# Side-job schedule of the attention phase: the tiles at which the previous step's second-half attention-times-value jobs run

A Trainium2 kernel in raw Bass, reviewed for correctness before it was run.

## The reference

~~~python
import numpy as np
import jax
import jax.numpy as jnp
def _softmax(x, axis=-1):
    return jax.nn.softmax(x, axis=axis)
def _gelu(x):
    return jax.nn.gelu(x, approximate=True)
def _silu(x):
    return jax.nn.silu(x)
def _sigmoid(x):
    return jax.nn.sigmoid(x)
def _layernorm(x, axis=-1, eps=1e-05):
    m = jnp.mean(x, axis=axis, keepdims=True)
    v = jnp.var(x, axis=axis, keepdims=True)
    return (x - m) / jnp.sqrt(v + eps)
def _scatter_add(tgt, idx, src, axis=0):
    return tgt.at[idx].add(src)
def _segment_sum(src, seg, n):
    return jax.ops.segment_sum(src, seg, n)
kernel_name = 'mk_hybrid_d1_jaxref_r8_ffb089'
def setup_inputs(seed: int=0):
    np.random.seed(seed)
    _w = jnp.asarray
    def _L0_attn_a_setup():
        import jax, jax.numpy as jnp
        import numpy as np
        DEPTH, DIM, H, DH, MKV, TOPK = (2, 128, 16, 64, 32, 64)
        INNER = H * DH
        FFD = 4 * DIM
        SCALE = DH ** (-0.5)
        EPS = 1e-05
        def layer_norm(x, g, b):
            mu = x.mean(-1, keepdims=True)
            var = ((x - mu) ** 2).mean(-1, keepdims=True)
            return (x - mu) * jax.lax.rsqrt(var + EPS) * g + b
        def attn_block(x, wq, wk, wv, mk, mv, pre, post, wo, bo):
            b, n, _ = x.shape
            q = (x @ wq).reshape(b, n, H, DH).transpose(0, 2, 1, 3)
            k = (x @ wk).reshape(b, n, H, DH).transpose(0, 2, 1, 3)
            v = (x @ wv).reshape(b, n, H, DH).transpose(0, 2, 1, 3)
            mk_b = jnp.broadcast_to(mk[None], (b, H, MKV, DH))
            mv_b = jnp.broadcast_to(mv[None], (b, H, MKV, DH))
            k = jnp.concatenate([mk_b, k], axis=2)
            v = jnp.concatenate([mv_b, v], axis=2)
            dots = jnp.einsum('bhid,bhjd->bhij', q, k) * SCALE
            dots = jnp.einsum('bhij,hk->bkij', dots, pre)
            neg = -jnp.finfo(dots.dtype).max
            j = n + MKV
            causal = jnp.arange(n)[:, None] + MKV < jnp.arange(j)[None, :]
            dots = jnp.where(causal[None, None], neg, dots)
            vk = jax.lax.top_k(dots, TOPK)[0][..., -1:]
            dots = jnp.where(dots < vk, neg, dots)
            attn = jax.nn.softmax(dots, axis=-1)
            attn = jnp.einsum('bhij,hk->bkij', attn, post)
            out = jnp.einsum('bhij,bhjd->bhid', attn, v)
            out = out.transpose(0, 2, 1, 3).reshape(b, n, INNER)
            return out @ wo + bo
        def ff_block(x, w1, b1, w2, b2):
            return jax.nn.gelu(x @ w1 + b1, approximate=False) @ w2 + b2
        key = jax.random.key(seed)
        ks = jax.random.split(key, 16)
        s = 0.02
        inp = {'x': jax.random.normal(ks[0], (4, 128, DIM), jnp.float32), 'ln1_g': jnp.ones((DEPTH, DIM), jnp.float32), 'ln1_b': jnp.zeros((DEPTH, DIM), jnp.float32), 'wq': jax.random.normal(ks[1], (DEPTH, DIM, INNER), jnp.float32) * s, 'wk': jax.random.normal(ks[2], (DEPTH, DIM, INNER), jnp.float32) * s, 'wv': jax.random.normal(ks[3], (DEPTH, DIM, INNER), jnp.float32) * s, 'mem_k': jax.random.normal(ks[4], (DEPTH, H, MKV, DH), jnp.float32), 'mem_v': jax.random.normal(ks[5], (DEPTH, H, MKV, DH), jnp.float32), 'pre_proj': jax.random.normal(ks[6], (DEPTH, H, H), jnp.float32), 'post_proj': jax.random.normal(ks[7], (DEPTH, H, H), jnp.float32), 'wo': jax.random.normal(ks[8], (DEPTH, INNER, DIM), jnp.float32) * s, 'bo': jnp.zeros((DEPTH, DIM), jnp.float32), 'ln2_g': jnp.ones((DEPTH, DIM), jnp.float32), 'ln2_b': jnp.zeros((DEPTH, DIM), jnp.float32), 'w1': jax.random.normal(ks[9], (DEPTH, DIM, FFD), jnp.float32) * s, 'b1': jnp.zeros((DEPTH, FFD), jnp.float32), 'w2': jax.random.normal(ks[10], (DEPTH, FFD, DIM), jnp.float32) * s, 'b2': jnp.zeros((DEPTH, DIM), jnp.float32)}
        return inp
    _L0_attn_a_in = _L0_attn_a_setup()
    def _L0_attn_b_setup():
        import jax, jax.numpy as jnp
        import numpy as np
        N_HEADS = 16
        def _heads(x, h):
            B, T, D = x.shape
            return x.reshape(B, T, h, D // h).transpose(0, 2, 1, 3)
        def _reference_tuple_inner(x, Wq, Wk, Wv, Wo, Wg, bg):
            h = N_HEADS
            q = _heads(x @ Wq.T, h)
            k = _heads(x @ Wk.T, h)
            v = _heads(x @ Wv.T, h)
            g = _heads(jax.nn.sigmoid(x @ Wg.T + bg), h)
            qf = jax.nn.softplus(q) * (g + 1e-06)
            kf = jax.nn.softplus(k)
            kv = kf[..., :, None] * v[..., None, :]
            kv_cum = jnp.cumsum(kv, axis=2)
            z_cum = jnp.cumsum(kf, axis=2)
            num = jnp.einsum('bhtd,bhtde->bhte', qf, kv_cum)
            den = jnp.einsum('bhtd,bhtd->bht', qf, z_cum) + 1e-06
            out = num / den[..., None]
            B, _, T, dh = out.shape
            out = out.transpose(0, 2, 1, 3).reshape(B, T, h * dh)
            out = out @ Wo.T
            return (out, kv_cum[:, :, -1], z_cum[:, :, -1])
        key = jax.random.key(seed)
        B, T, D = (1, 256, 128)
        ks = jax.random.split(key, 7)
        s = 0.02
        return {'x': jax.random.normal(ks[0], (B, T, D), jnp.float32), 'Wq': jax.random.normal(ks[1], (D, D), jnp.float32) * s, 'Wk': jax.random.normal(ks[2], (D, D), jnp.float32) * s, 'Wv': jax.random.normal(ks[3], (D, D), jnp.float32) * s, 'Wo': jax.random.normal(ks[4], (D, D), jnp.float32) * s, 'Wg': jax.random.normal(ks[5], (D, D), jnp.float32) * s, 'bg': jax.random.normal(ks[6], (D,), jnp.float32) * s}
    _L0_attn_b_in = _L0_attn_b_setup()
    def _L0_ffn_setup():
        import jax, jax.numpy as jnp
        import numpy as np
        DIM = 128
        NUM_EXPERTS = 8
        HIDDEN = 512
        CAP_FACTOR = 2.0
        B, S = (4, 256)
        key = jax.random.key(seed)
        ks = jax.random.split(key, 6)
        scale_r = 1.0 / np.sqrt(DIM)
        scale_1 = 1.0 / np.sqrt(DIM)
        scale_2 = 1.0 / np.sqrt(HIDDEN)
        return {'x': jax.random.normal(ks[0], (B, S, DIM), dtype=jnp.float32), 'router_w': jax.random.uniform(ks[1], (NUM_EXPERTS, DIM), jnp.float32, -scale_r, scale_r), 'w1': jax.random.uniform(ks[2], (NUM_EXPERTS, DIM, HIDDEN), jnp.float32, -scale_1, scale_1), 'b1': jax.random.uniform(ks[3], (NUM_EXPERTS, HIDDEN), jnp.float32, -scale_1, scale_1), 'w2': jax.random.uniform(ks[4], (NUM_EXPERTS, HIDDEN, DIM), jnp.float32, -scale_2, scale_2), 'b2': jax.random.uniform(ks[5], (NUM_EXPERTS, DIM), jnp.float32, -scale_2, scale_2)}
    _L0_ffn_in = _L0_ffn_setup()
    _d = {'L0_attn_a_x': _L0_attn_a_in['x'], 'L0_attn_a_ln1_g': _L0_attn_a_in['ln1_g'], 'L0_attn_a_ln1_b': _L0_attn_a_in['ln1_b'], 'L0_attn_a_wq': _L0_attn_a_in['wq'], 'L0_attn_a_wk': _L0_attn_a_in['wk'], 'L0_attn_a_wv': _L0_attn_a_in['wv'], 'L0_attn_a_mem_k': _L0_attn_a_in['mem_k'], 'L0_attn_a_mem_v': _L0_attn_a_in['mem_v'], 'L0_attn_a_pre_proj': _L0_attn_a_in['pre_proj'], 'L0_attn_a_post_proj': _L0_attn_a_in['post_proj'], 'L0_attn_a_wo': _L0_attn_a_in['wo'], 'L0_attn_a_bo': _L0_attn_a_in['bo'], 'L0_attn_a_ln2_g': _L0_attn_a_in['ln2_g'], 'L0_attn_a_ln2_b': _L0_attn_a_in['ln2_b'], 'L0_attn_a_w1': _L0_attn_a_in['w1'], 'L0_attn_a_b1': _L0_attn_a_in['b1'], 'L0_attn_a_w2': _L0_attn_a_in['w2'], 'L0_attn_a_b2': _L0_attn_a_in['b2'], 'L0_attn_b_Wq': _L0_attn_b_in['Wq'], 'L0_attn_b_Wk': _L0_attn_b_in['Wk'], 'L0_attn_b_Wv': _L0_attn_b_in['Wv'], 'L0_attn_b_Wo': _L0_attn_b_in['Wo'], 'L0_attn_b_Wg': _L0_attn_b_in['Wg'], 'L0_attn_b_bg': _L0_attn_b_in['bg'], 'L0_ffn_router_w': _L0_ffn_in['router_w'], 'L0_ffn_w1': _L0_ffn_in['w1'], 'L0_ffn_b1': _L0_ffn_in['b1'], 'L0_ffn_w2': _L0_ffn_in['w2'], 'L0_ffn_b2': _L0_ffn_in['b2']}
    _x0 = _d['L0_attn_a_x']
    _d['L0_attn_a_x'] = jax.random.normal(jax.random.fold_in(jax.random.key(seed), 1), (16, 256, 128), dtype=_x0.dtype)
    del _x0
    return _d
def reference(L0_attn_a_x, L0_attn_a_ln1_g, L0_attn_a_ln1_b, L0_attn_a_wq, L0_attn_a_wk, L0_attn_a_wv, L0_attn_a_mem_k, L0_attn_a_mem_v, L0_attn_a_pre_proj, L0_attn_a_post_proj, L0_attn_a_wo, L0_attn_a_bo, L0_attn_a_ln2_g, L0_attn_a_ln2_b, L0_attn_a_w1, L0_attn_a_b1, L0_attn_a_w2, L0_attn_a_b2, L0_attn_b_Wq, L0_attn_b_Wk, L0_attn_b_Wv, L0_attn_b_Wo, L0_attn_b_Wg, L0_attn_b_bg, L0_ffn_router_w, L0_ffn_w1, L0_ffn_b1, L0_ffn_w2, L0_ffn_b2):
    def _L0_attn_a_ref(x, ln1_g, ln1_b, wq, wk, wv, mem_k, mem_v, pre_proj, post_proj, wo, bo, ln2_g, ln2_b, w1, b1, w2, b2):
        import jax, jax.numpy as jnp
        import numpy as np
        DEPTH, DIM, H, DH, MKV, TOPK = (2, 128, 16, 64, 32, 64)
        INNER = H * DH
        FFD = 4 * DIM
        SCALE = DH ** (-0.5)
        EPS = 1e-05
        def layer_norm(x, g, b):
            mu = x.mean(-1, keepdims=True)
            var = ((x - mu) ** 2).mean(-1, keepdims=True)
            return (x - mu) * jax.lax.rsqrt(var + EPS) * g + b
        def attn_block(x, wq, wk, wv, mk, mv, pre, post, wo, bo):
            b, n, _ = x.shape
            q = (x @ wq).reshape(b, n, H, DH).transpose(0, 2, 1, 3)
            k = (x @ wk).reshape(b, n, H, DH).transpose(0, 2, 1, 3)
            v = (x @ wv).reshape(b, n, H, DH).transpose(0, 2, 1, 3)
            mk_b = jnp.broadcast_to(mk[None], (b, H, MKV, DH))
            mv_b = jnp.broadcast_to(mv[None], (b, H, MKV, DH))
            k = jnp.concatenate([mk_b, k], axis=2)
            v = jnp.concatenate([mv_b, v], axis=2)
            dots = jnp.einsum('bhid,bhjd->bhij', q, k) * SCALE
            dots = jnp.einsum('bhij,hk->bkij', dots, pre)
            neg = -jnp.finfo(dots.dtype).max
            j = n + MKV
            causal = jnp.arange(n)[:, None] + MKV < jnp.arange(j)[None, :]
            dots = jnp.where(causal[None, None], neg, dots)
            vk = jax.lax.top_k(dots, TOPK)[0][..., -1:]
            dots = jnp.where(dots < vk, neg, dots)
            attn = jax.nn.softmax(dots, axis=-1)
            attn = jnp.einsum('bhij,hk->bkij', attn, post)
            out = jnp.einsum('bhij,bhjd->bhid', attn, v)
            out = out.transpose(0, 2, 1, 3).reshape(b, n, INNER)
            return out @ wo + bo
        def ff_block(x, w1, b1, w2, b2):
            return jax.nn.gelu(x @ w1 + b1, approximate=False) @ w2 + b2
        for l in range(DEPTH):
            a = attn_block(layer_norm(x, ln1_g[l], ln1_b[l]), wq[l], wk[l], wv[l], mem_k[l], mem_v[l], pre_proj[l], post_proj[l], wo[l], bo[l])
            x = a + x
            f = ff_block(layer_norm(x, ln2_g[l], ln2_b[l]), w1[l], b1[l], w2[l], b2[l])
            x = f + x
        return x
    def _L0_attn_b_ref(x, Wq, Wk, Wv, Wo, Wg, bg):
        import jax, jax.numpy as jnp
        import numpy as np
        N_HEADS = 16
        def _heads(x, h):
            B, T, D = x.shape
            return x.reshape(B, T, h, D // h).transpose(0, 2, 1, 3)
        def _reference_tuple_inner(x, Wq, Wk, Wv, Wo, Wg, bg):
            h = N_HEADS
            q = _heads(x @ Wq.T, h)
            k = _heads(x @ Wk.T, h)
            v = _heads(x @ Wv.T, h)
            g = _heads(jax.nn.sigmoid(x @ Wg.T + bg), h)
            qf = jax.nn.softplus(q) * (g + 1e-06)
            kf = jax.nn.softplus(k)
            kv = kf[..., :, None] * v[..., None, :]
            kv_cum = jnp.cumsum(kv, axis=2)
            z_cum = jnp.cumsum(kf, axis=2)
            num = jnp.einsum('bhtd,bhtde->bhte', qf, kv_cum)
            den = jnp.einsum('bhtd,bhtd->bht', qf, z_cum) + 1e-06
            out = num / den[..., None]
            B, _, T, dh = out.shape
            out = out.transpose(0, 2, 1, 3).reshape(B, T, h * dh)
            out = out @ Wo.T
            return (out, kv_cum[:, :, -1], z_cum[:, :, -1])
        return _reference_tuple_inner(x, Wq, Wk, Wv, Wo, Wg, bg)[0]
    def _L0_ffn_ref(x, router_w, w1, b1, w2, b2):
        import jax, jax.numpy as jnp
        import numpy as np
        DIM = 128
        NUM_EXPERTS = 8
        HIDDEN = 512
        CAP_FACTOR = 2.0
        B, S = (4, 256)
        Bz, Sz, Dz = x.shape
        E = router_w.shape[0]
        capacity = max(1, int(Sz * CAP_FACTOR / E) + 1)
        scores = jax.nn.softmax(jnp.einsum('bsd,ed->bse', x, router_w), axis=-1)
        scores_t = jnp.swapaxes(scores, 1, 2)
        gate_vals, sel_idx = jax.lax.top_k(scores_t, capacity)
        b_idx = jnp.arange(Bz)[:, None, None]
        tokens = x[b_idx, sel_idx]
        h = jnp.einsum('becd,edh->bech', tokens, w1) + b1[None, :, None, :]
        h = jax.nn.gelu(h, approximate=False)
        y = jnp.einsum('bech,ehd->becd', h, w2) + b2[None, :, None, :]
        gated = y * gate_vals[..., None]
        out = jnp.zeros_like(x).at[b_idx, sel_idx].add(gated)
        return out
    x = L0_attn_a_x
    x = x + _L0_attn_a_ref(_layernorm(x, axis=-1), L0_attn_a_ln1_g, L0_attn_a_ln1_b, L0_attn_a_wq, L0_attn_a_wk, L0_attn_a_wv, L0_attn_a_mem_k, L0_attn_a_mem_v, L0_attn_a_pre_proj, L0_attn_a_post_proj, L0_attn_a_wo, L0_attn_a_bo, L0_attn_a_ln2_g, L0_attn_a_ln2_b, L0_attn_a_w1, L0_attn_a_b1, L0_attn_a_w2, L0_attn_a_b2)
    x = x + _L0_ffn_ref(_layernorm(x, axis=-1), L0_ffn_router_w, L0_ffn_w1, L0_ffn_b1, L0_ffn_w2, L0_ffn_b2)
    x = x + _L0_attn_b_ref(_layernorm(x, axis=-1), L0_attn_b_Wq, L0_attn_b_Wk, L0_attn_b_Wv, L0_attn_b_Wo, L0_attn_b_Wg, L0_attn_b_bg)
    x = x + _L0_ffn_ref(_layernorm(x, axis=-1), L0_ffn_router_w, L0_ffn_w1, L0_ffn_b1, L0_ffn_w2, L0_ffn_b2)
    return x
_drawn_inputs = setup_inputs
def setup_inputs(seed=0):
    import zlib
    import numpy as np
    out = dict(_drawn_inputs(seed))
    spreads = {'L0_attn_a_ln1_g': (1.0, 0.2),
     'L0_attn_a_ln1_b': (0.0, 0.1),
     'L0_attn_a_bo': (0.0, 0.1),
     'L0_attn_a_ln2_g': (1.0, 0.6),
     'L0_attn_a_ln2_b': (0.0, 0.8),
     'L0_attn_a_b1': (0.0, 0.401),
     'L0_attn_a_b2': (0.0, 0.1)}
    factors = {'L0_attn_b_Wq': 8.0,
     'L0_attn_b_Wk': 8.0,
     'L0_attn_b_Wv': 8.0,
     'L0_attn_b_Wo': 8.0,
     'L0_attn_b_Wg': 8.0,
     'L0_attn_b_bg': 64.0,
     'L0_ffn_b1': 8.0,
     'L0_ffn_b2': 6.902}
    for name, (base, spread) in spreads.items():
        noise = np.random.default_rng([zlib.crc32(name.encode()), seed]).standard_normal(out[name].shape)
        drawn = base * np.exp(spread * noise) if base else spread * noise
        out[name] = jnp.asarray(drawn.astype(out[name].dtype))
    for name, factor in factors.items():
        out[name] = (out[name] * factor).astype(out[name].dtype)
    return out
~~~

## The kernel before

This version passed the check below.

Parts that the change does not touch are left out, as marked.

~~~python
from contextlib import ExitStack
import concourse.bass as bass
from concourse import mybir
ALU = mybir.AluOpType
ACT = mybir.ActivationFunctionType
F32 = mybir.dt.float32
P = 128
B, T, D = 16, 256, 128
TT = T // P
H, DH, MKV, TOPK = 16, 64, 32, 64
DEPTH = 2
NC_H = H * DH // P
J = MKV + T
FC = 4 * D // P
ROWS = P // H
TILES = T // ROWS
HALF = TILES // TT
STEPS = 4
WI = [MKV + P, J]
EPS = 1e-5
MASKED = -(2.0 ** 126)
TAKEN = -3.0e38
DR, XS, ES = 4, 4, 4
def width(t):
    return ROWS * (t + 1) + MKV
def key_chunks(w):
    return [(j, min(P, w - j)) for j in range(0, w, P)]
class Turns:
    def __init__(self, names, banks):
        self.at = {name: n for n, name in enumerate(names)}
        self.banks = banks
    def bank(self, name):
        return self.at[name] % self.banks
    def full(self, name):
        return self.at[name] // self.banks + 1
    def free(self, name):
        return self.at[name] // self.banks
def wait(eng, sem, value):
    if value > 0:
        eng.wait_ge(sem, value)
def side_plan():
    plan = {t: [] for t in range(TILES)}
    for n in range(4):
        plan[2 + n].append(("av1", n))
    for h in range(H):
        plan[6 + h // 4].append(("dots1", h))
    plan[9].append(("wo1", 0))
    plan[12].append(("turn_ff", 0))
    plan[14] += [("up", 0), ("up", 1)]
    plan[16].append(("down", 0))
    for n in range(4):
        plan[18 + n].append(("av0", n))
    plan[22].append(("wo0", 0))
    plan[22].append(("turn_qkv", 0))
    for c in range(NC_H):
        plan[24 + c // 4].append(("qk", c))
    for h in range(H):
        plan[26 + h // 8].append(("dots0", h))
    for n in range(6):
        plan[28 + n // 2].append(("v", n))
    return plan
ADD_WO1, BRING, ADD_DOWN, STATS_QKV, KMEM, ADD_WO0 = 12, 14, 18, 20, 22, 26
PLAN = side_plan()
FIRST_JOBS = [("turn_qkv", 0)] + [("qk", c) for c in range(NC_H)] + [("dots0", h) for h in range(H)] \
    + [("v", n) for n in range(6)]
LAST_JOBS = [("av1", n) for n in range(4)] + [("wo1", 0), ("turn_ff", 0), ("up", 0), ("up", 1), ("down", 0)]
SIDE_BANKS = 4
def takes_bank(job):
    return not (job[0] in ("av0", "av1") and job[1] % 2)
def side_turns(jobs_of_steps):
    return Turns([(s,) + job for s, jobs in jobs_of_steps for job in jobs if takes_bank(job)], SIDE_BANKS)
def program(nc, a, out):
    with ExitStack() as ctx:
        def sb(name, shape, where=None):
            return (where or ctx).enter_context(nc.sbuf_tensor(name, shape, F32))
        def sem(name):
            return ctx.enter_context(nc.semaphore(name))
        x = sb("x", [P, B + 2, TT * D])
        ident = sb("ident", [P, P])
        minus_half = sb("minus_half", [P, TT])
        ones = sb("ones", [1, P])
        mv = sb("mv", [P, 2, TT, 2])
        bst = sb("bst", [P, TT, 6])
        rstd = sb("rstd", [P, 2, TT])
        shift = sb("shift", [P, 2, TT])
        vare = sb("vare", [P, TT])
        s_load = sem("s_load")
        s_set = sem("s_set")
        s_diag = sem("s_diag")
        s_out = sem("s_out")
        s_tail = sem("s_tail")
        s_mask = sem("s_mask")
        banks = [ctx.enter_context(nc.psum_tensor(f"bank{i}", [P, 512], F32)) for i in range(8)]
        attention(nc, a, x, ident, minus_half, ones, mv, bst, rstd, shift, vare, banks, s_load, s_set, s_diag)
        tail(nc, a, x, ident, minus_half, mv, bst, rstd, vare, banks, s_tail, s_mask)
        with nc.Block() as block:
            @block.sync
            def _(sp):
                sp.dma_start(out.rearrange("b (t p) d -> p b t d", p=P),
                             x[:, 1:B + 1, :].rearrange("p b (t d) -> p b t d", t=TT)).then_inc(s_out, 16)
                sp.wait_ge(s_out, 16)
def attention(nc, a, x, ident, minus_half, ones, mv, bst, rstd, shift, vare, banks, s_load, s_set, s_diag):
    with ExitStack() as ctx:
        def sb(name, shape):
            return ctx.enter_context(nc.sbuf_tensor(name, shape, F32))
        sems = []
        def sem(name):
            s = ctx.enter_context(nc.semaphore(name))
            sems.append(s)
            return s
        wq = sb("wq", [P, DEPTH, H * DH])
        wk = sb("wk", [P, DEPTH, H * DH])
        wv = sb("wv", [P, DEPTH, H * DH])
        wo = sb("wo", [P, DEPTH, NC_H, D])
        w1 = sb("w1", [P, DEPTH, FC * P])
        w2 = sb("w2", [P, DEPTH, FC, D])
        gains = sb("gains", [P, 4, DEPTH])
        b1 = sb("b1", [P, DEPTH, FC])
        bo = sb("bo", [1, DEPTH, D])
        b2 = sb("b2", [1, DEPTH, D])
        pre = sb("pre", [P, DEPTH, P])
        post = sb("post", [P, DEPTH, H * ROWS])
        own = sb("own", [P, ROWS])
        stack = sb("stack", [P, 2, DEPTH, H])
        causal = sb("causal", [P, ROWS])
        z = sb("z", [P, 2, TT * D])
        xh = sb("xh", [P, TT * D])
        xnT = sb("xnT", [P, MKV + T])
        qT = sb("qT", [P, NC_H, T])
        kmem = sb("kmem", [P, DEPTH, NC_H, MKV])
        kT = sb("kT", [P, NC_H, J])
        v = sb("v", [P, 2, 3, H * DH])
        dots = [sb(f"dots{i}", [P, H, WI[i]]) for i in range(TT)]
        gathered = sb("gathered", [P, DR, J])
        mixed = sb("mixed", [P, XS, J])
        left = sb("left", [P, 2, J])
        top = sb("top", [P, XS, TOPK])
        nmax = sb("nmax", [P, XS])
        e = sb("e", [P, ES, J])
        total = sb("total", [P, 2])
        rtotal = sb("rtotal", [P, 2])
        spost = sb("spost", [P, 2, H * ROWS])
        pT = [[sb(f"pT{i}{c}", [n, H, P]) for c, (_, n) in enumerate(key_chunks(WI[i]))] for i in range(TT)]
        oT = sb("oT", [P, NC_H, P])
        gT = sb("gT", [P, FC, T])
        mix_bank, post_bank, side_bank = banks[0:2], banks[2:4], banks[4:8]
        with nc.Block() as block:
            @block.sync
            def _(sp):
                loads = [
                    (x[:, 1:3, :].rearrange("p b (t d) -> p b t d", t=TT),
                     a["x"][0:2].rearrange("b (t p) d -> p b t d", p=P)),
                    (x[:, 3:B + 1, :].rearrange("p b (t d) -> p b t d", t=TT),
                     a["x"][2:B].rearrange("b (t p) d -> p b t d", p=P)),
                    (wq[:, :, :], a["wq"].rearrange("l p n -> p l n")),
                    (wk[:, :, :], a["wk"].rearrange("l p n -> p l n")),
                    (wv[:, :, :], a["wv"].rearrange("l p n -> p l n")),
                    (gains[:, :, :], a["gains"]),
                    (b1[:, :, :], a["b1"]),
                    (bo[:, :, :], a["bo"][None, :, :]),
                    (b2[:, :, :], a["b2"][None, :, :]),
                ]
                for l in range(DEPTH):
                    loads.append((wo[:, l, :, :], a["wo"][l].rearrange("(c p) n -> p c n", p=P)))
                    loads.append((w2[:, l, :, :], a["w2"][l].rearrange("(c p) n -> p c n", p=P)))
                    loads.append((w1[:, l, :], a["w1"][l]))
                    for hh in range(2):
                        loads.append((kmem[hh * DH:(hh + 1) * DH, l, :, :],
                                      a["mem_kT"][l].rearrange("(c hh) d m -> hh d c m", hh=2)[hh]))
                for to, source in loads:
                    sp.dma_start(to, source).then_inc(s_load, 16)
                for n, name in enumerate(("pre", "post")):
                    for i in range(ROWS):
                        sp.dma_start(stack[i * H:(i + 1) * H, n, :, :], a[name].rearrange("l h k -> h l k")) \
                          .then_inc(s_diag, 16)
                sp.wait_ge(s_load, 16 * len(loads))
                sp.wait_ge(s_diag, 16 * 2 * ROWS)
            @block.gpsimd
            def _(pool):
                pool.memset(ident[:, :], 0.0).then_inc(s_set, 1)
                pool.memset(own[:, :], 1.0).then_inc(s_set, 1)
                pool.memset(causal[:, :], 0.0).then_inc(s_set, 1)
                pool.memset(ones[:, :], 1.0).then_inc(s_set, 1)
                pool.memset(minus_half[:, :], -0.5).then_inc(s_set, 1)
                pool.wait_ge(s_set, 3)
                pool.affine_select(out=ident[:, :], in_=ident[:, :], compare_op=ALU.not_equal, fill=1.0, base=0,
                                   pattern=[[-1, P]], channel_multiplier=1).then_inc(s_set, 1)
                pool.affine_select(out=causal[:, :], in_=causal[:, :], compare_op=ALU.is_ge, fill=MASKED, base=0,
                                   pattern=[[-H, ROWS]], channel_multiplier=1).then_inc(s_set, 1)
                pool.affine_select(out=own[:, :], in_=own[:, :], compare_op=ALU.is_ge, fill=0.0, base=0,
                                   pattern=[[-H, ROWS]], channel_multiplier=1).then_inc(s_set, 1)
                pool.wait_ge(s_set, 8)
                pool.affine_select(out=own[:, :], in_=own[:, :], compare_op=ALU.is_ge, fill=0.0, base=H - 1,
                                   pattern=[[H, ROWS]], channel_multiplier=-1).then_inc(s_set, 1)
            @block.vector
            def _(dve):
                for buf in (z[:, :, :], xnT[:, 0:MKV], x[:, 0, :], x[:, B + 1, :], v[:, :, :, :]):
                    dve.memset(buf, 0.0)
                for half in pT:
                    for chunk in half:
                        dve.memset(chunk[:, :, :], 0.0)
                dve.wait_ge(s_set, 9)
                dve.wait_ge(s_diag, 16 * 2 * ROWS)
                for l in range(DEPTH):
                    dve.tensor_tensor(pre[:, l, :].rearrange("p (i k) -> p i k", i=ROWS),
                                      stack[:, 0, l, None, :].broadcast_to([P, ROWS, H]),
                                      own[:, :, None].broadcast_to([P, ROWS, H]), ALU.mult)
                    dve.tensor_tensor(post[:, l, :].rearrange("p (k i) -> p k i", i=ROWS),
                                      stack[:, 1, l, :, None].broadcast_to([P, H, ROWS]),
                                      own[:, None, :].broadcast_to([P, H, ROWS]), ALU.mult)
        s_gath = [sem(f"s_gath{i}") for i in range(DR)]
        s_vmem = sem("s_vmem")
        s_kmem = sem("s_kmem")
        s_mix = sem("s_mix")
        s_x = sem("s_x")
        s_masked = sem("s_masked")
        s_max = sem("s_max")
        s_dve = sem("s_dve")
        s_nmax = sem("s_nmax")
        s_e = sem("s_e")
        s_r = sem("s_r")
        s_spost = sem("s_spost")
        s_post = sem("s_post")
        s_p = sem("s_p")
        s_full = [sem(f"s_full{i}") for i in range(SIDE_BANKS)]
        s_free = [sem(f"s_free{i}") for i in range(SIDE_BANKS)]
        s_xin = sem("s_xin")
        s_stats = sem("s_stats")
        s_pool = sem("s_pool")
        s_norm = sem("s_norm")
        def run(jobs_of_steps, ln_order, tiles, x_done, x_new):
            turns = Turns([(s,) + job for s, jobs in jobs_of_steps for job in jobs if takes_bank(job)], SIDE_BANKS)
            now = {s: (s % STEPS) // 2 for s, _ in jobs_of_steps}
            done = {s: ((s - 1) % STEPS) // 2 for s, _ in jobs_of_steps}
            coming = {s: ((s + 1) % STEPS) // 2 for s, _ in jobs_of_steps}
            def acquire(pe, s, job):
                b = turns.bank((s,) + job)
                wait(pe, s_free[b], turns.free((s,) + job))
                return side_bank[b], s_full[b]
            def filled(eng, s, job):
                b = turns.bank((s,) + job)
                eng.wait_ge(s_full[b], turns.full((s,) + job))
                return side_bank[b], s_free[b]
            def emptied(eng, s, job):
# ... lines 245 to 330 left out
            def pe_side(pe, s, name, n):
                if name == "dots1":
                    pe_dots(pe, s, 1, n)
                elif name == "dots0":
                    pe_dots(pe, s, 0, n)
                elif name == "av1":
                    pe_av(pe, s, 1, n, (s - 1) % 2)
                elif name == "av0":
# ... lines 339 to 368 left out
            def act_side(act, s, name, n):
                if name in ("wo0", "wo1", "down") or not takes_bank((name, n + 1)) and n % 2 == 0:
                    return
                if name in ("av0", "av1"):
                    bank, free = filled(act, s, (name, n - 1))
                    act.copy(oT[:, 2 * (n - 1):2 * (n - 1) + 4, :].rearrange("p c i -> p (c i)"), bank[:, :]) \
# ... lines 375 to 661 left out
EXPERTS, HIDDEN = 8, 512
CAPACITY = int(T * 2.0 / EXPERTS) + 1
HC = HIDDEN // P
GROUP = 4
LH, LD = 16, D // 16
LV = LD + 1
ROWG = 4
LEPS = 1e-6
class Tail:
    def __init__(self, nc, ctx, x, ident, minus_half, mv, bst, rstd, vare):
        self.nc, self.x, self.ident, self.minus_half = nc, x, ident, minus_half
        self.mv, self.bst, self.rstd, self.vare = mv, bst, rstd, vare
        self.xh = ctx.enter_context(nc.sbuf_tensor("xh2", [P, 2, TT * D], F32))
        self.xnT = ctx.enter_context(nc.sbuf_tensor("xnT2", [P, 2, T], F32))
        names = ("s_agg", "s_stat", "s_vare", "s_rstd", "s_tok", "s_turned", "s_xnT")
        self.sems = [ctx.enter_context(nc.semaphore(name)) for name in names]
# ... lines 678 to 723 left out
class Experts:
    def __init__(self, nc, a, ctx):
        def sb(name, shape):
            return ctx.enter_context(nc.sbuf_tensor(name, shape, F32))
# ... lines 728 to 733 left out
        for n in range(EXPERTS):
            self.loads.append((self.w1[:, n, :], a["ew1"][n]))
            self.loads.append((self.w2[:, n, :, :], a["ew2"][n].rearrange("(c p) n -> p c n", p=P)))
        self.xall = sb("xall", [P, B, T])
        self.score = sb("score", [P, TT, B, EXPERTS])
# ... lines 739 to 757 left out
        self.sem = {name: ctx.enter_context(nc.semaphore("e" + name)) for name in names}
# ... lines 759 to 979 left out
class Linear:
    def __init__(self, nc, a, ctx):
        def sb(name, shape):
            return ctx.enter_context(nc.sbuf_tensor(name, shape, F32))
        self.wT = sb("lwT", [P, 5, D])
        self.nbg = sb("nbg", [P, 1])
        self.loads = [(self.wT[:, n, :], a[name]) for n, name in enumerate(("lq", "lk", "lg", "lv", "lo"))]
        self.loads.append((self.nbg[:, :], a["lbg"]))
        self.head = sb("lhead", [P, LH])
        self.fourth = sb("lfourth", [P, ROWG])
# ... lines 990 to 1004 left out
        self.sem = {name: ctx.enter_context(nc.semaphore("l" + name)) for name in names}
# ... lines 1006 to 1212 left out
def kernel(**inputs):
# ... lines 1214 to 1235 left out
    for name, value in laid.items():
        arrays[f"in_{name}"] = value
        args[name] = nc.dram_tensor(f"in_{name}", value.shape, _mybir.dt.from_np(value.dtype), kind="ExternalInput").ap()
    out = nc.dram_tensor("out", (B, T, D), _mybir.dt.float32, kind="ExternalOutput").ap()
# ... lines 1240 to 1242 left out
~~~

## The change

Each step spreads side work (value products, dots, output projection, feed-forward, next projections) over the 32 tiles of the main softmax pipeline. The change moves the four `av1` jobs, which finish the previous step's second query half, from tiles 2..5 to tiles 4..7. This gives the tail of the previous step's pipeline two more tiles to deliver `pT[1]` before TensorE consumes it. The results still reach `oT` before `wo1` at tile 9.

~~~diff
--- before.py
+++ after.py
@@ -40,9 +40,9 @@
         eng.wait_ge(sem, value)
 def side_plan():
     plan = {t: [] for t in range(TILES)}
     for n in range(4):
-        plan[2 + n].append(("av1", n))
+        plan[4 + n].append(("av1", n))
     for h in range(H):
         plan[6 + h // 4].append(("dots1", h))
     plan[9].append(("wo1", 0))
     plan[12].append(("turn_ff", 0))
~~~

## The check

The check is the build for the chip, then a run in the instruction-level simulator with its race detector on. The run must end, and the outputs must be finite and agree with the reference within bounds. The ways it can end:

A. it passes
B. a data race: two accesses to the same memory (SBUF, PSUM or DRAM) that nothing orders, a PSUM bank conflict among them
C. a semaphore race: a wait that different increments can meet, or an increment or clear that is not ordered with a wait and can change what the wait sees
D. deadlock or hang: instructions wait on each other for ever, whether the build finds the cycle, the simulator stops, or the run times out
E. NaN or inf turns up in an output or on the way
F. wrong values: finite, but they differ from the reference by more than the check allows
G. a read of memory that was never written or still holds another tile's data, or an access out of bounds
H. the build refuses the kernel: no space, an operand or instruction that the hardware rules do not allow, or a check of the builder such as low-precision accumulation
I. the chip stops the program with an error

## The review, before the run

The change alters only where four jobs sit in `PLAN`. `H=16`, `ROWS=8`, `TILES=32` and `SIDE_BANKS=4`. Shapes, dtypes, numerics and operands are untouched, so the risk lies in ordering and bank turns.

**Data buffers**
- `pT[1]` of step s-1 is read by `av1`. It belongs to the second query half, so tiles 16..31 of step s should be its next writers. Reading at 4..7 instead of 2..5 is later than its producers and well before that overwrite. Safe.
- `v` is double buffered, and `pe_av(pe, s, 1, n, (s - 1) % 2)` picks the old half. The next `v` jobs start at tile 28. Safe.
- `oT` is filled by ACT on the odd `av1` jobs. `wo1` is at tile 9, still after `av1` 3 at tile 7, and `av0` refills `oT` only from tile 18. Safe.
- `dots[1]`, `qT` and `kT` are not touched by `av1`.

**PSUM side banks**
`takes_bank` returns false for odd `av` jobs: `return not (job[0] in ("av0", "av1") and job[1] % 2)`. So `av1` 2 acquires a bank and `av1` 3 fills its other half. ACT skips the even job. On the odd one it calls `filled(act, s, (name, n - 1))` and copies all of `bank[:, :]`, which is 512 columns or four chunks of `oT`. The bank can therefore be freed only after TensorE has executed `av1` 3.

`av1` is appended before `dots1`, so the lists are now:
- `plan[4] = [av1 0]` and `plan[5] = [av1 1]`
- `plan[6] = [av1 2, dots1 0, 1, 2, 3]`
- `plan[7] = [av1 3, dots1 4, 5, 6, 7]`

The bank-taking order is the same as before the change: `av1 0, av1 2, dots1 0, dots1 1, ...`. What moved is `av1` 3, which now follows `dots1` 3 on TensorE. Let `av1` 2 have turn m:

| job | turn | bank |
|---|---|---|
| `av1 2` | m | m % 4 |
| `dots1 0` | m+1 | (m+1) % 4 |
| `dots1 1` | m+2 | (m+2) % 4 |
| `dots1 2` | m+3 | (m+3) % 4 |
| `dots1 3` | m+4 | m % 4 |

`dots1` 3 needs the bank that `av1` 2 still holds. `acquire` does `wait(pe, s_free[b], turns.free(...))` with value (m+4)//4 = m//4 + 1, meaning turn m must have been emptied. Before it, `s_free[b]` can reach only m//4.

The increment for turn m comes from ACT's copy at `av1` 3. That copy waits for `s_full[b]` >= m//4 + 1, which should be signalled by the second half of the pair. TensorE runs its stream in order and stands at `dots1` 3 in tile 6, so it never reaches `av1` 3 in tile 7. TensorE waits for ACT and ACT waits for TensorE.

The conclusion does not depend on m, because the distance is exactly four turns over four banks. In the old plan `av1` 3 ran at tile 5, before any `dots1`. `av0` at 18..21 has nothing between its pairs. `av1` 0 and 1, at tiles 4 and 5, are also clean.

**Could hidden lines rescue it?**
- Signalling `s_full` on the even job would let ACT copy a half-filled bank, and the version that passed would have raced.
- `act_side` returns early only for `wo0`, `wo1`, `down` and even `av` jobs, so `dots1` probably also drains through ACT. ACT would then stand at `dots1` 3 before its own `av1` 3 copy, and early signalling would not help.
- Only an emission loop that runs tile 7's `av1` before tile 6's `dots1` would help, and nothing visible suggests one.

**Other failures first?** The waits gate every bank, so TensorE stops before overwriting anything and no race precedes the stall. Semaphore counts derive from the unchanged turn order. No allocation changes, so the build has nothing new to refuse.

The place that deserves the least trust is `plan[4 + n].append(("av1", n))` together with the `dots1` line below it. The pair of `av1` 2 and 3 now straddles four bank acquisitions.

Chances: A 4%, B 2%, C 1%, D 90%, E 0.5%, F 1%, G 0.5%, H 0.5%, I 0.5%.

Forecast: D

## The result

The version deadlocked.

~~~text
DeadlockException: Deadlock detected!
simulate(): machine quiescent with 48 timeline(s) still parked — deadlock:
  core 0 I-2599: parked on SemWait { wait: SyncWait { sync_type: semaphore, id: 124, ant_name: Some("s_full1"), wait_mode: sem_ge_imm, wait_value: Some(2), wait_reg: None }, receive_overhead_ns: 8 }
  core 0 I-2601: parked on DeviceAcquire { device: Engine { engine: Activation, component: WAIT_STAGE }, role: OTHER, parts: DeviceParts { mask: 65535, mode: 0 } }
  core 0 I-2603: parked on DeviceAcquire { device: Engine { engine: Activation, component: WAIT_STAGE }, role: OTHER, parts: DeviceParts { mask: 65535, mode: 0 } }
  core 0 I-2605: parked on DeviceAcquire { device: Engine { engine: Activation, component: WAIT_STAGE }, role: OTHER, parts: DeviceParts { mask: 65535, mode: 0 } }
  core 0 I-2607: parked on DeviceAcquire { device: Engine { engine: Activation, component: WAIT_STAGE }, role: OTHER, parts: DeviceParts { mask: 65535, mode: 0 } }
  core 0 I-2609: parked on DeviceAcquire { device: Engine { engine: Activation, component: WAIT_STAGE }, role: OTHER, parts: DeviceParts { mask: 65535, mode: 0 } }
  core 0 I-2611: parked on DeviceAcquire { device: Engine { engine: Activation, component: WAIT_STAGE }, role: OTHER, parts: DeviceParts { mask: 65535, mode: 0 } }
  core 0 I-4239: parked on SemWait { wait: SyncWait { sync_type: semaphore, id: 118, ant_name: Some("s_e"), wait_mode: sem_ge_imm, wait_value: Some(9), wait_reg: None }, receive_overhead_ns: 11 }
  core 0 I-440: parked on SemWait { wait: SyncWait { sync_type: semaphore, id: 128, ant_name: Some("s_free1"), wait_mode: sem_ge_imm, wait_value: Some(5), wait_reg: None }, receive_overhead_ns: 0 }
  core 0 I-772: parked on DeviceAcquire { device: Engine { engine: PE, component: WAIT_STAGE }, role: OTHER, parts: DeviceParts { mask: 65535, mode: 0 } }
  core 0 I-772: parked on SemWait { wait: SyncWait { sync_type: semaphore, id: 128, ant_name: Some("s_free1"), wait_mode: sem_ge_imm, wait_value: Some(1), wait_reg: None }, receive_overhead_ns: 29 }
  core 0 I-773: parked on DeviceAcquire { device: Engine { engine: PE, component: WAIT_STAGE }, role: OTHER, parts: DeviceParts { mask: 65535, mode: 0 } }
  core 0 I-774: parked on DeviceAcquire { device: Engine { engine: PE, component: WAIT_STAGE }, role: OTHER, parts: DeviceParts { mask: 65535, mode: 0 } }
  core 0 I-775: parked on DeviceAcquire { device: Engine { engine: PE, component: WAIT_STAGE }, role: OTHER, parts: DeviceParts { mask: 65535, mode: 0 } }
[cut]
~~~

## The repair

A later version passed the same check. Against the failing version:

~~~diff
--- before.py
+++ after.py
@@ -35,37 +35,37 @@
         return self.at[name] // self.banks + 1
     def free(self, name):
         return self.at[name] // self.banks
 def wait(eng, sem, value):
     if value > 0:
         eng.wait_ge(sem, value)
 def side_plan():
     plan = {t: [] for t in range(TILES)}
     for n in range(4):
-        plan[4 + n].append(("av1", n))
+        plan[2 + n].append(("av1", n))
     for h in range(H):
         plan[6 + h // 4].append(("dots1", h))
     plan[9].append(("wo1", 0))
     plan[12].append(("turn_ff", 0))
     plan[14] += [("up", 0), ("up", 1)]
     plan[16].append(("down", 0))
     for n in range(4):
         plan[18 + n].append(("av0", n))
     plan[22].append(("wo0", 0))
     plan[22].append(("turn_qkv", 0))
     for c in range(NC_H):
         plan[24 + c // 4].append(("qk", c))
     for h in range(H):
         plan[26 + h // 8].append(("dots0", h))
     for n in range(6):
         plan[28 + n // 2].append(("v", n))
     return plan
-ADD_WO1, BRING, ADD_DOWN, STATS_QKV, KMEM, ADD_WO0 = 12, 14, 18, 20, 22, 26
+ADD_WO1, BRING, ADD_DOWN, STATS_QKV, KMEM, ADD_WO0 = 12, 14, 18, 20, 22, 24
 PLAN = side_plan()
 FIRST_JOBS = [("turn_qkv", 0)] + [("qk", c) for c in range(NC_H)] + [("dots0", h) for h in range(H)] \
     + [("v", n) for n in range(6)]
 LAST_JOBS = [("av1", n) for n in range(4)] + [("wo1", 0), ("turn_ff", 0), ("up", 0), ("up", 1), ("down", 0)]
 SIDE_BANKS = 4
 def takes_bank(job):
     return not (job[0] in ("av0", "av1") and job[1] % 2)
 def side_turns(jobs_of_steps):
     return Turns([(s,) + job for s, jobs in jobs_of_steps for job in jobs if takes_bank(job)], SIDE_BANKS)
~~~

## Which parts matter

Each of these was run through the same check:

- only the part of the repair at lines 44 to 44 (from `plan[4 + n].append(("av1", n))`) of the failing version: passed the check
- only the part of the repair at lines 62 to 62 (from `ADD_WO1, BRING, ADD_DOWN, STATS_QKV, KMEM, ADD_WO0 = 12, 14, 18, 20, 2`) of the failing version: deadlocked, as before

## Why

The fault is `plan[4 + n].append(("av1", n))`, read together with the unchanged `plan[6 + h // 4].append(("dots1", h))`. The jobs `av1` 2 and `av1` 3 share one side bank, because `takes_bank` refuses a turn to odd `av` jobs. ACT empties that bank only at the odd job, through `filled(act, s, (name, n - 1))` and a copy of the whole bank. Before the change the last `av1` stood at tile 5, ahead of every `dots1`. After it, `plan[6]` holds `av1` 2 and `dots1` 0..3, and `plan[7]` holds `av1` 3 and `dots1` 4..7.

Count the turns of a run whose first bank-taking job is `av1` 0, with the semaphores at zero:

- `av1` 0 has turn 0, bank 0.
- `av1` 2 has turn 1, bank 1.
- `dots1` 0, 1 and 2 have turns 2, 3 and 4, banks 2, 3 and 0.
- `dots1` 3 has turn 5, bank 1.

`dots1` 2 gets bank 0, because `av1` 1 at tile 5 completes the first pair. For `dots1` 3, `free` gives 5 // 4 = 1 and `full` gives 5 // 4 + 1 = 2. These are the two values in the message: I-772 is parked on `s_free1` >= 1 with PE instructions queued behind it, and I-2599 on `s_full1` >= 2 with Activation instructions queued behind it.

In the plan's order, which the two parked waits fit on TensorE and on ACT alike, `dots1` 3 stands in tile 6 and `av1` 3 in tile 7. TensorE waits at `dots1` 3 for bank 1 to be emptied once. That increment belongs to ACT's copy at `av1` 3, later in ACT's stream. ACT waits at its own `dots1` 3 for bank 1 to be filled a second time, which is the matmul TensorE cannot start. Neither reaches `av1` 3.

The other printed waits look like followers. `s_free1` >= 5 is the count that emptying `dots1` 15 would bring (turn 17, bank 1), which fits a reader of the finished dots. The engines of I-440 and of the wait on `s_e` >= 9 are not printed.

The run of the first part decides the repair: restoring `plan[2 + n]` alone passed. It puts `av1` 3 at tile 5, before `dots1` on both engines, so the copy that frees bank 1 precedes the job that needs it. The turn order of the bank-taking jobs is the same in both versions. The line therefore cures the cycle and does not hide it from the check. Changing `ADD_WO0` from 26 to 24 alone deadlocked as before, so it has nothing to do with the fault.

By the same reasoning `plan[3 + n]` should also avoid this cycle, since `av1` 3 would then be appended to tile 6 ahead of `dots1` (not run).

The lines that emit the jobs and raise `s_full` and `s_free` are left out, so the order of the jobs on each engine and the point at which each increment is attached are inferred. The message does not name the step. Turns 1 and 5 fit the first planned step of a run counted from zero. The distance of four turns over four banks is the same in every step with this plan, so the first one reached stalls.

## On a chip

It would hang on a chip too, because the cycle lies in the kernel's own semaphore waits and not in a rule of the simulator. The Trainium skill's PSUM page says ScalarE's queue is strict FIFO and TensorE's matmuls start in program order, so neither engine could pass its `dots1` 3 to reach `av1` 3; no run on a chip is shown.

## The review in hindsight

The review was right in both letter and cause. The deciding step was noticing that the order of turns had not changed while the unbanked `av1` 3 had moved: "What moved is `av1` 3, which now follows `dots1` 3 on TensorE." Its table then put `dots1` 3 four turns after `av1` 2, on the same bank for any m, which made the result independent of the hidden starting turn.

One detail is off. The main account has ACT parked at `av1` 3, waiting for `s_full[b]` >= m//4 + 1. With m = 1 that is 1, while the tool shows 2, which is the fill of `dots1` 3. ACT stood one job earlier, at its own `dots1` 3. The review did give this as probable: "ACT would then stand at `dots1` 3 before its own `av1` 3 copy". `act_side` as printed supports it, since its early return does not name `dots1`. Making that the main cycle would also have closed the question of early signalling without appeal to a race.

## What to carry to other kernels

When jobs move in a static schedule over rotating banks, list for each job both the turn that takes a bank and the later job that lets the bank be emptied. Between the two, in the stream of the engine that fills the banks and of the engine that empties them, there must be fewer later bank-taking jobs than banks. A job that takes no turn of its own is easy to overlook: moving it can leave every bank's counts as they were and still close a cycle.
